# A change to a kernel

A Trainium2 kernel in raw Bass. Each change is traced through the code before it is run; then its result is given, and at the end why.

## The inputs

From the reference program:

~~~python
kernel_name = 'mk_xattn_ffn_d4_seqx_r8_d6fe4b'
~~~

The reference program's inputs, by name, type and shape:

~~~text
x: float32 [16, 56, 128]
ctx_1024: float32 [16, 1500, 128]
mask_BxS2_bk0: bool [16, 1500]
L0_xattn_Wq: float32 [128, 128]
L0_ffn_Wg: float32 [128, 8]
L0_ffn_bg: float32 [8]
L0_ffn_W1: float32 [8, 128, 512]
L0_ffn_b1: float32 [8, 512]
L0_ffn_W2: float32 [8, 512, 128]
L0_ffn_b2: float32 [8, 128]
L1_xattn_Wq1: float32 [128, 128]
L1_xattn_Wk1: float32 [128, 128]
L1_xattn_Wv1: float32 [128, 128]
L1_xattn_Wq2: float32 [128, 128]
L1_xattn_Wk2: float32 [128, 128]
L1_xattn_Wv2: float32 [128, 128]
L1_xattn_fc1_w: float32 [128, 128]
L1_xattn_fc1_b: float32 [128]
L1_xattn_fc2_w: float32 [128, 128]
L1_xattn_fc2_b: float32 [128]
L1_xattn_ln1_g: float32 [128]
L1_xattn_ln1_b: float32 [128]
L1_xattn_ln2_g: float32 [128]
L1_xattn_ln2_b: float32 [128]
L1_xattn_ln3_g: float32 [128]
L1_xattn_ln3_b: float32 [128]
L1_ffn_w_gate: float32 [384, 128]
L1_ffn_w_up: float32 [384, 128]
L1_ffn_w_down: float32 [128, 384]
L2_xattn_Wq: float32 [128, 1024]
L2_xattn_bq: float32 [1024]
L2_xattn_Wv: float32 [128, 1024]
L2_xattn_bv: float32 [1024]
L2_xattn_Wfc: float32 [1152, 128]
L2_xattn_bfc: float32 [128]
L2_xattn_gamma: float32 [128]
L2_xattn_beta: float32 [128]
L2_ffn_Win: float32 [128, 64]
L2_ffn_bin_: float32 [64]
L2_ffn_W1: float32 [64, 16]
L2_ffn_b1: float32 [64, 16]
L2_ffn_W2: float32 [64, 16]
L2_ffn_b2: float32 [64]
L2_ffn_Wout: float32 [64, 128]
L2_ffn_bout: float32 [128]
L3_xattn_W_Q: float32 [128, 128]
L3_xattn_b_Q: float32 [128]
L3_xattn_W_K: float32 [128, 128]
L3_xattn_b_K: float32 [128]
L3_xattn_W_V: float32 [128, 128]
L3_xattn_b_V: float32 [128]
L3_xattn_W_O: float32 [128, 128]
L3_xattn_b_O: float32 [128]
L3_ffn_router_w: float32 [128, 8]
L3_ffn_w1: float32 [8, 128, 512]
L3_ffn_b1: float32 [8, 512]
L3_ffn_w2: float32 [8, 512, 128]
L3_ffn_b2: float32 [8, 128]
L3_ffn_gamma: float32 [8, 128]
L3_ffn_beta: float32 [8, 128]
~~~

## The kernel

This version passes the check below. Parts that the changes do not touch are left out, as marked.

~~~python
from contextlib import ExitStack
import numpy as np
import concourse.bass as bass
from concourse import mybir
F32 = mybir.dt.float32
F32R = mybir.dt.float32r
I32 = mybir.dt.int32
U8 = mybir.dt.uint8
ALU = mybir.AluOpType
ACT = mybir.ActivationFunctionType
X_AXIS = mybir.AxisListType.X
XY_AXES = mybir.AxisListType.XY
BATCH, TOK, D = 16, 56, 128
PAIRS = BATCH // 2
HALF = 64
KEYS = 1500
CHUNK = 125
# ... lines 18 to 20 left out
BANK_KEYS = KEYS // BANKS
# ... lines 22 to 28 left out
GCHUNKS = FFN1 // 128
QBLOCK = 32
ROUND = 12582912.0
M2, INNER = 64, 16
NEG = -3.0e38
HALF_TOK = BATCH // 2 * TOK
# ... lines 35 to 37 left out
PART = CHUNKS // 2
# ... lines 39 to 45 left out
        self.eng, self.sem, self.n, self.base = eng, sem, 0, 0
# ... lines 47 to 50 left out
def settle(eng, passed):
    eng.sem_inc(passed, 1)
# ... lines 53 to 59 left out
def run_steps(eng, total, lag, unroll, step, peeled=0):
# ... lines 61 to 72 left out
class Stack:
# ... lines 74 to 76 left out
    def sem(self, ctx, name):
        sem = ctx.enter_context(self.nc.semaphore(f"{self.stage}_{name}"))
        if self.stage != "all":
            self.used.append(sem.num)
        return sem
# ... lines 82 to 94 left out
    def keep_busy(self, pe, bank, count):
        for _ in range(count):
            pe.matmul(self.PS[:, bank, 0:128], self.ident[:, :], self.ident[:, :], start=True, stop=True)
    def sb(self, ctx, name, shape, dt=F32):
        return ctx.enter_context(self.nc.sbuf_tensor(f"{self.stage}_{name}", shape, dt))
# ... lines 100 to 108 left out
    chain(v.scalar_tensor_tensor(out=out, in0=tt, scalar=2.25, in1=out, op0=ALU.add, op1=ALU.mult))
    chain(v.tensor_tensor(y2, out, out, ALU.mult))
    chain(v.tensor_tensor(tt, y2, far, ALU.mult))
    chain(v.scalar_tensor_tensor(out=y2, in0=tt, scalar=5.0 / 3.0, in1=tt, op0=ALU.add, op1=ALU.mult))
    chain(v.scalar_tensor_tensor(out=out, in0=y2, scalar=1.25, in1=out, op0=ALU.add, op1=ALU.mult))
def layer_norm(v, chain, dst, src, w, eps, ready=None):
    stats, mv, rstd, work = w
    for t in range(PAIRS):
        last = v.bn_stats(stats[:, t, :], src[:, t, :])
    chain(last)
    for t in range(PAIRS):
        last = v.bn_aggr(mv[:, t, :], stats[:, t, :])
# ... lines 121 to 123 left out
        last = v.tensor_scalar(dst[:, t, :], src[:, t, :], mv[:, t, 0:1], rstd[:, t:t + 1],
                               ALU.subtract, ALU.mult)
# ... lines 126 to 131 left out
class Kernel(Stack):
# ... lines 133 to 135 left out
    def setup(self):
        nc, t = self.nc, self.t
        self.stage = "init"
        with ExitStack() as ctx:
            zeroed, marked, x_in, step = (self.sem(ctx, n) for n in ("zeroed", "marked", "x_in", "step"))
            X, ident, blockm, valid, pick, rowmask, kidx, e_idx, ones = (
# ... lines 142 to 177 left out
            def _(sp):
                xv = t["x"].rearrange("(t two) q d -> two q t d", two=2)
                sp.wait_ge(zeroed, 1)
                for par in range(2):
                    sp.dma_start(X[HALF * par:HALF * par + TOK, :, :], xv[par]).then_inc(x_in, 16)
                sp.wait_ge(x_in, 32)
    def local_attention(self, stage, self_keys, load_ahead=None):
        nc, t = self.nc, self.t
        self.stage = stage
        X, XN, ident, blockm, PS = self.X, self.XN, self.ident, self.blockm, self.PS
        scale = 1.0 / np.sqrt(8.0) if self_keys else 1.0 / np.sqrt(float(D))
        with ExitStack() as ctx:
# ... lines 190 to 193 left out
            S = self.sb(ctx, "S", [128, PAIRS, 128])
# ... lines 195 to 230 left out
            def _(pe):
# ... lines 232 to 274 left out
                for k in range(2):
# ... lines 276 to 279 left out
                    mm.then_inc(z_ps, 1)
# ... lines 281 to 283 left out
            def _(act):
# ... lines 285 to 293 left out
                act.activation(S[:, :, :], S[:, :, :], ACT.Exp, scale=scale).then_inc(p_ready, 1)
# ... lines 295 to 301 left out
            def _(v):
# ... lines 303 to 337 left out
                v.wait_ge(z_ps, 2)
# ... lines 339 to 350 left out
    def moe(self, stage, final, ahead=(), home=None):
        nc, t = self.nc, self.t
        self.stage = stage
        X, XN, ident, PS = self.X, self.XN, self.ident, self.PS
        W1, W2 = (t["L3_ffn_w1"], t["L3_ffn_w2"]) if final else (t["L0_ffn_W1"], t["L0_ffn_W2"])
        B1 = t["b1T3"] if final else t["b1T0"]
        with ExitStack() as ctx:
# ... lines 358 to 370 left out
            add = self.sb(ctx, "add", [EXPERTS, D])
# ... lines 372 to 382 left out
            (w_in, g_in, h_zero, xn_ready, xt_ps, xt_in, lg_ps, l_ready, p_ready, g_ready, gt_ps, gt_in,
             add_ps, step) = (self.sem(ctx, n) for n in (
# ... lines 385 to 489 left out
            def _(act):
# ... lines 491 to 499 left out
                def experts(i):
                    for s in range(2):
                        for half in range(2):
                            if half == 0:
                                wait_for(act, w_used[1 - s], i + s)
                            for c in range(FCHUNKS):
                                act.wait_ge(h_ps, 16 * i + 8 * s + 4 * half + c + 1)
                                settle(act, self.passed)
                                act.activation(
                                    HT[:, c, 4 * half:4 * half + 4, :, 0:TOK].rearrange("p t a q -> p (t a) q"),
                                    PS[:, c, 0:HALF_TOK].rearrange("p (t q) -> p t q", q=TOK), ACT.Gelu,
                                    bias=b1[:, bass.ds(2 * i + s, 1), c]).then_inc(h_in[c], 1)
# ... lines 512 to 546 left out
            def _(v):
# ... lines 548 to 558 left out
                v.sem_inc(g_ready, 1)
# ... lines 560 to 562 left out
                def experts(i):
                    for s in range(2):
# ... lines 565 to 567 left out
                        if first:
# ... lines 569 to 573 left out
                            v.sem_inc(g_in, 1)
# ... lines 575 to 577 left out
                        if final:
# ... lines 579 to 581 left out
                            v.sem_inc(y_used[s], 1)
# ... lines 583 to 601 left out
                        else:
# ... lines 603 to 607 left out
                            v.sem_inc(y_used[s], 1)
                        assert chain.n == per_expert, chain.n
                expert_pairs(v, experts)
    def first_experts(self, ahead, l2):
        nc, t = self.nc, self.t
        self.stage = "l0f"
        X, XN, ident, PS = self.X, self.XN, self.ident, self.PS
        RING = 6
        with ExitStack() as ctx:
            XT = self.sb(ctx, "XT", [128, PAIRS, 128])
            acc = XT[:, :, :].rearrange("p t (a q) -> p (t a) q", a=2)
            piece = lambda at, n: l2.both[:, at:at + n]
# ... lines 620 to 631 left out
            add = self.sb(ctx, "add", [EXPERTS, D])
# ... lines 633 to 636 left out
            (w_in, xn_ready, xt_ps, xt_in, xth_in, xtl_in, lg_ps, l_ready, p_ready, g_ready, gt_ps, gt_in, add_ps,
             h_ps, h_in, hh_in, hl_in, y_ps, y_used, sum_in, x_ps, step) = (self.sem(ctx, n) for n in (
# ... lines 639 to 752 left out
            def _(act):
# ... lines 754 to 774 left out
                for i in range(2 * FCHUNKS * EXPERTS):
# ... lines 776 to 780 left out
                    if i == 2 * FCHUNKS - 1:
                        for k in range(2):
                            act.wait_ge(gt_ps, k + 1)
                            act.copy(GT[:, HALF_TOK * k:HALF_TOK * k + HALF_TOK].rearrange("p (b q) -> p b q", q=TOK),
# ... lines 785 to 801 left out
            def _(v):
                chain = Chain(v, step)
                layer_norm(v, chain, XN, X, ln, 1e-5, xn_ready)
# ... lines 805 to 812 left out
                v.sem_inc(g_ready, 1)
# ... lines 814 to 820 left out
                def weighed(e, half):
# ... lines 822 to 825 left out
                    v.tensor_tensor(wide(tmp), wide(PS[:, 4 + 2 * (e % 2) + half, 0:HALF_TOK]),
# ... lines 827 to 830 left out
                for e in range(EXPERTS):
# ... lines 832 to 836 left out
                    if e == 0:
                        chain(v.memset(acc[:, :, TOK:HALF], 0.0))
                        for half in range(2):
                            v.wait_ge(add_ps, half + 1)
                            v.tensor_copy(halves(half), wide(PS[:, 6 + half, 0:HALF_TOK])).then_inc(sum_in, 1)
# ... lines 842 to 844 left out
                for half in range(2):
                    v.wait_ge(x_ps, half + 1)
                    at = X[:, 4 * half:4 * half + 4, :]
                    chain(v.tensor_tensor(at, PS[:, half, :].rearrange("p (j m) -> p j m", m=128), at, ALU.add))
    def gates(self, v, chain, logits, lg, red, G, l_ready, p_ready, final, bias):
# ... lines 850 to 852 left out
        if bias is None:
            chain(v.tensor_copy(L, logits))
        else:
            chain(v.tensor_tensor(L, logits, bias[:, :].unsqueeze(1).to_broadcast(shape), ALU.add))
# ... lines 857 to 875 left out
    def layer_one(self, l2):
        t = self.t
        self.stage = "l1"
        with ExitStack() as whole:
            WQ = self.sb(whole, "WQ", [128, 3 * FFN1])
            ctx = whole.enter_context(ExitStack())
# ... lines 882 to 905 left out
    def cross_attention(self, w, col, row, gb, w_in, W, WQ, ffn_in, l2):
        nc, t = self.nc, self.t
        self.stage = "l1c"
        X, XN, ident, PS = self.X, self.XN, self.ident, self.PS
        scale = 1.0 / float(np.sqrt(8.0))
        with ExitStack() as ctx:
# ... lines 912 to 922 left out
            COUNT, LENGTH, TOP, BIAS, SUM, INV = range(6)
            (fold_ps, fold_in, xt_ps, xt_in, qt_ps, qt_in, xr_in, e_ps, cnt_in, len_ps, len_in,
             pad_in, top_in, p_in, pt_ps, pt_in, o_ps, o_in, step, ot_ps, ot_in, z_ps,
             n2_ready, h_ps, h_in, y_ps) = (self.sem(ctx, n) for n in (
                 "fold_ps", "fold_in", "xt_ps", "xt_in", "qt_ps", "qt_in", "xr_in", "e_ps", "cnt_in",
                 "len_ps", "len_in", "pad_in", "top_in", "p_in", "pt_ps", "pt_in", "o_ps",
                 "o_in", "step", "ot_ps", "ot_in", "z_ps", "n2_ready", "h_ps", "h_in", "y_ps"))
# ... lines 930 to 950 left out
            def _(pe):
# ... lines 952 to 963 left out
                def one(n, u, known):
# ... lines 965 to 975 left out
                    if live(known, 1, PAIRS):
                        pe.wait_ge(p_in, n)
                        for b in range(BANKS):
                            for j in range(4):
                                at = CHUNK * (4 * b + j)
                                mm = pe.transpose(PS[0:CHUNK, 3 * (1 - u) + b, 128 * j:128 * j + 128],
                                                  P[1 - u][:, at:at + CHUNK], ident[:, :])
# ... lines 983 to 1006 left out
                for k in range(2):
# ... lines 1008 to 1011 left out
                    mm.then_inc(z_ps, 1)
                self.keep_busy(pe, 0, 40)
# ... lines 1014 to 1028 left out
                self.keep_busy(pe, 2, 46)
            @block.scalar
            def _(act):
# ... lines 1032 to 1039 left out
                def one(n, u, known):
# ... lines 1041 to 1047 left out
                    if live(known, 0, PAIRS):
# ... lines 1049 to 1051 left out
                        act.activation(P[u][:, :], P[u][:, :], ACT.Exp, bias=small[:, BIAS, u:u + 1],
                                       scale=scale, accum_out=small[:, SUM, u:u + 1]).then_inc(p_in, 1)
# ... lines 1054 to 1061 left out
                for k in range(2):
                    act.wait_ge(h_ps, k + 1)
                    act.activation(flat(QT)[:, 512 * k:512 * k + 512], PS[:, 6 + k, :], ACT.Relu,
                                   bias=col[:, 0:1]).then_inc(h_in, 1)
            @block.vector
            def _(v):
                chain = Chain(v, step)
# ... lines 1069 to 1072 left out
                def one(n, u, known):
                    if live(known, 0, PAIRS):
# ... lines 1075 to 1094 left out
                        v.tensor_scalar(small[:, BIAS, u:u + 1], small[:, TOP, u:u + 1], -scale, None,
# ... lines 1096 to 1106 left out
                v.wait_ge(z_ps, 2)
# ... lines 1108 to 1112 left out
                v.sem_inc(n2_ready, 1)
# ... lines 1114 to 1119 left out
                chain(v.tensor_tensor(X[:, :, :], X[:, :, :], XN[:, :, :], ALU.add))
    def dequantised_weights(self, v, chain, W, WQ, wmax):
# ... lines 1122 to 1128 left out
        chain(v.tensor_scalar(WQ[:, :], WQ[:, :], ROUND, -ROUND, ALU.add, ALU.add))
# ... lines 1130 to 1141 left out
        b.both = both = self.sb(ctx, "cTs", [128, 2 * KEYS + 2 * HEADS * D], F32R)
# ... lines 1143 to 1148 left out
    def head_weights(self, ctx, b):
# ... lines 1150 to 1156 left out
        piece = lambda a, i, n: a[:, n * i:n * i + n]
        b.feats = [[piece(b.QP, i, KEYS) for i in (0, 1)], [piece(b.QP, i, KEYS) for i in (2, 3)],
                   [piece(spare, i, KEYS) for i in range(2)],
                   [b.cT[:, :], b.CH[:, :, :].rearrange("p h d -> p (h d)")[:, 0:KEYS]]]
        keys = b.QP[0:CHUNK, 2 * two:2 * two + 5 * part]
        b.keys = [[piece(keys, i, part) for i in (0, 1)], [piece(keys, i, part) for i in (2, 3)],
                  [piece(W3[0:CHUNK, :], i, part) for i in range(2)], [piece(keys, 4, part), b.c[:, :]]]
        b.bias, b.bo = self.sb(ctx, "bias", [HEADS // 2, 2, 128]), self.sb(ctx, "bo", [128, 1])
    def load_head_weights(self, sp, b):
# ... lines 1166 to 1169 left out
        for k, name in enumerate(("bq", "bv")):
            sp.dma_start(b.bias[:, k, :], t[f"L2_xattn_{name}"].rearrange("(i p) -> i p", p=128)
# ... lines 1172 to 1177 left out
    def load_keys(self, sp, b, n):
        s = n % SLOTS
        for par in range(2):
            keys = self.t["ctx_1024"][2 * n + par].rearrange("(c k) d -> k c d", k=CHUNK)
            for rows in (slice(0, EVEN), slice(EVEN, CHUNK)):
                sp.dma_start(b.keys[s][par][rows].rearrange("k (c d) -> k c d", d=D), keys[rows]
                             ).then_inc(b.keys_in[s], 16)
    def load_context(self, sp, b, n):
        one = bass.ds(n, 1)
        sp.dma_start(b.cT[:, :], self.t["ctxT"][one].rearrange("a d k -> d (a k)")).then_inc(b.raw_in, 16)
        sp.dma_start(b.c[:, :].rearrange("k (c d) -> k c d", d=D), self.t["ctx_1024"][one].rearrange(
            "a (c k) d -> k (a c) d", k=CHUNK)).then_inc(b.raw_in, 16)
    def quantised_ffn(self, WQ, l2):
        nc, t = self.nc, self.t
        self.stage = "l1q"
        X, XN, ident, PS = self.X, self.XN, self.ident, self.PS
        with ExitStack() as ctx:
            XT = self.sb(ctx, "XT", [128, 2, HALF_TOK])
            WT = self.sb(ctx, "WT", [128, 3 * GCHUNKS, 128])
# ... lines 1197 to 1218 stand in the diff
            def _(sp):
                self.load_context(sp, l2, 0)
# ... lines 1221 to 1226 stand in the diff
                def spread(n):
                    pe.wait_ge(top_in, n + 1)
                    pe.transpose(PS[:, 7, 0:128], red[:, n:n + 1].to_broadcast([128, 128]), ident[:, :]
                                 ).then_inc(top_ps, 1)
                def products(a, b, g, banks):
                    for i in range(4 * g, 4 * g + 4):
                        for odd in range(2):
                            rows = slice(HALF * odd, HALF * odd + HALF)
                            mm = pe.matmul(PS[:, banks[odd], 128 * (i % 4):128 * (i % 4) + 128], l2.W[a][rows, i, :],
                                           l2.W[b][rows, i, :], start=True, stop=True)
                            if i % 4 == 3:
                                mm.then_inc(b_ps, 1)
                for k in range(3):
                    for j in range(GCHUNKS):
                        at = FFN1 * k + 128 * j
                        mm = pe.transpose(PS[:, k, 128 * j:128 * j + 128], WQ[:, at:at + 128], ident[:, :])
# ... lines 1243 to 1248 left out
                pe.wait_ge(b_in, 1)
# ... lines 1250 to 1254 left out
                pe.wait_ge(b_in, 4)
                for i, b in enumerate(ORDER):
                    pe.wait_ge(xt_in, 1 + i // 3)
                    pe.matmul(PS[:, b, 0:HALF_TOK], WT[:, GCHUNKS + b // 2, :], XT[:, b % 2, :],
                              start=True, stop=True).then_inc(g_ps, 1)
                for i, b in enumerate(ORDER):
                    pe.wait_ge(g_in, i + 1)
                    pe.matmul(PS[:, b, 0:HALF_TOK], WT[:, b // 2, :], XT[:, b % 2, :],
# ... lines 1263 to 1266 left out
                products("wvT", "wo", 0, ORDER[0:2])
                spread(UQ)
                pe.wait_ge(u_in, 4)
                products("wvT", "wo", 1, ORDER[2:4])
                for k in range(2):
                    mm = pe.transpose(PS[:, 6, 8 * k:8 * k + 8], l2.bias[:, k, :], ident[0:8, 0:8])
                mm.then_inc(bias_ps, 1)
                spread(G2)
                pe.wait_ge(bias_in, 1)
                for i in range(HEADS // 2):
                    pe.matmul(PS[:, 6, 64 + 2 * i:66 + 2 * i], l2.W["wvT"][:, i, :], BD[:, i, :],
                              start=True, stop=True)
                for i in range(HEADS // 2):
                    mm = pe.matmul(PS[:, 6, 96:97], l2.W["wo"][:, i, :], bvT[:, i:i + 1],
                                   start=(i == 0), stop=(i == HEADS // 2 - 1))
# ... lines 1282 to 1294 stand in the diff
            def _(act):
                for k in range(3):
                    act.wait_ge(wt_ps, k + 1)
                    act.copy(WT[:, GCHUNKS * k:GCHUNKS * k + GCHUNKS, :].rearrange("p c m -> p (c m)"),
                             PS[:, k, 0:FFN1]).then_inc(wt_in, 1)
                four = lambda a, g: a.rearrange("p (i two d) -> p i two d", two=2, d=D)[
                    :, 4 * (g // 2):4 * (g // 2) + 4, g % 2, :]
                bank = lambda n: PS[:, n, :].rearrange("p (i d) -> p i d", d=D)
                for g in range(4):
                    act.wait_ge(b_ps, 2 * (g // 2) + 2)
                    act.copy(four(l2.BHh, g), bank(3 + g))
                    act.copy(four(BHf[:, :], g), bank(3 + g)).then_inc(b_in, 1)
                def joined(g, n):
                    act.wait_ge(b_ps, 4 + 2 * (g // 2) + 2)
                    act.copy(four(l2.CH[:, :, :].rearrange("p h d -> p (h d)"), g), bank(n)).then_inc(b_in, 1)
                for dst, ps, done in ((Gt, g_ps, g_in), (U, u_ps, u_in)):
                    for i, b in enumerate(ORDER):
                        act.wait_ge(ps, i + 1)
                        act.copy(part(dst, b), PS[:, b, 0:HALF_TOK]).then_inc(done, 1)
# ... lines 1314 to 1332 stand in the diff
                firsts = [0]
                def largest(n, src):
                    chain(v.tensor_reduce(red[:, n:n + 1], src, X_AXIS, ALU.max, apply_absolute_value=True))
                def scales(n, over=None):
                    v.wait_ge(top_ps, n + 1)
                    last = v.tensor_reduce(red[:, n:n + 1], PS[:, 7, 0:128], X_AXIS, ALU.max)
                    chain(last)
                    if over is not None:
                        chain(v.tensor_scalar(red[:, n:n + 1], red[:, n:n + 1], sc[:, over, 0:1], None, ALU.mult))
                    chain(v.tensor_scalar(sc[:, n, 0:1], red[:, n:n + 1], 1.0 / 32767.0, 1e-12, ALU.mult, ALU.max))
                    chain(v.reciprocal(sc[:, n, 1:2], sc[:, n, 0:1]))
                    if over is not None:
                        chain(v.tensor_scalar(sc[:, n, 1:2], sc[:, n, 1:2], sc[:, over, 0:1], None, ALU.mult))
                def rounded(a, n, done):
                    return v.tensor_scalar(a, a, sc[:, n, 1:2], ROUND, ALU.mult, ALU.add).then_inc(done, 1)
                def low_products(g):
                    v.wait_ge(b_in, 2 * (g // 2) + 2)
                    v.tensor_tensor(l2.BHl[:, 512 * g:512 * g + 512], BHf[:, 512 * g:512 * g + 512],
                                    l2.BHh[:, 512 * g:512 * g + 512], ALU.subtract).then_inc(bl_in, 1)
                layer_norm(v, chain, XN, X, ln, 1e-5)
# ... lines 1353 to 1355 left out
                low_products(0)
                scales(XQ)
                for k in range(2):
                    rounded(XN[:, 4 * k:4 * k + 4, :].rearrange("p t d -> p (t d)"), XQ, x_ready)
                for k in range(2):
                    v.wait_ge(xt_ps, k + 1)
                    v.tensor_scalar(XT[:, k, :].rearrange("p (b q) -> p b q", q=TOK),
                                    PS[:, 1 + 2 * k, :].rearrange("p (b q) -> p b q", q=HALF)[:, :, 0:TOK],
                                    -ROUND, sc[:, XQ, 0:1], ALU.add, ALU.mult).then_inc(xt_in, 1)
                def part_maxima(n, a, done):
                    for i, b in enumerate(ORDER):
# ... lines 1367 to 1370 left out
                def chunk_maxima(n, a, before):
                    for j in range(GCHUNKS):
                        v.wait_ge(prod_in, before + j + 1)
                        last = v.tensor_reduce(most[:, n, j:j + 1], chunk(a, j), X_AXIS, ALU.max,
# ... lines 1375 to 1378 left out
                def quantised(a, n, done=None):
                    for i in range(GCHUNKS + 1):
                        if i < GCHUNKS:
                            rounded(chunk(a, i), n, first_in)
                        if i > 0:
                            v.wait_ge(first_in, firsts[0] + i)
                            last = v.tensor_scalar(chunk(a, i - 1), chunk(a, i - 1), -ROUND, sc[:, n, 0:1],
                                                   ALU.add, ALU.mult)
                            if done is not None:
                                last.then_inc(done, 1)
                            else:
                                last.then_inc(step, 1)
                                chain.n += 1
                    firsts[0] += GCHUNKS
                part_maxima(GQ, Gt, g_in)
                top_of(GQ, 6)
                low_products(1)
                scales(GQ)
                quantised(Gt, GQ, sig_ready)
# ... lines 1398 to 1409 stand in the diff
                    v.scalar_tensor_tensor(out=chunk(Gt, j), in0=chunk(SG, j), scalar=1.0 / 65536.0,
# ... lines 1411 to 1418 stand in the diff
                for j in range(GCHUNKS):
                    v.wait_ge(u2_in, j + 1)
# ... lines 1421 to 1442 stand in the diff
        with ExitStack() as whole:
            inner = whole.enter_context(ExitStack())
            b.cc = self.sb(inner, "cc", [CHUNK, 2, CHUNKS, 2, D], F32R)
            b.high_in, b.split = self.sem(inner, "high_in"), self.sem(inner, "split")
            heads = lambda g: b.QP[:, :].rearrange("p (b h q) -> p b h q", b=BATCH, h=HEADS)[
                :, 8 * g:8 * g + 8]
            tokens = lambda g: b.XT[:, 4 * g:4 * g + 4, :].rearrange("p t (a q) -> p (t a) q", a=2)[
                :, :, 0:TOK]
            self.project_heads(b, heads)
            self.attend(b)
            inner.close()
            self.combine_halves(b, heads, tokens)
    def project_heads(self, b, heads):
        nc, t = self.nc, self.t
        self.stage = "l2fold"
        X, XN, ident, PS = self.X, self.XN, self.ident, self.PS
        scale = 1.0 / float(np.sqrt(64.0))
        with ExitStack() as ctx:
            XTh, XTl = (self.sb(ctx, n, [128, PAIRS, 128], F32R) for n in ("XTh", "XTl"))
            ln = self.norm_scratch(ctx)
            xn_ready, xt_ps, xt_in, xtl_in, q_ps, q_in, ql_in, step = (self.sem(ctx, n) for n in (
                "xn_ready", "xt_ps", "xt_in", "xtl_in", "q_ps", "q_in", "ql_in", "step"))
# ... lines 1465 to 1467 left out
            def _(pe):
                self.keep_busy(pe, 0, 30)
# ... lines 1470 to 1474 left out
                for n in range(2 * HEADS):
# ... lines 1476 to 1479 left out
                    h, q = n // 2, PS[:, 4 + n % 4, 0:HALF_TOK]
# ... lines 1481 to 1485 left out
            def queries(n):
                dst = heads(n % 2)[:, :, n // 2, :]
                src = PS[:, 4 + n % 4, 0:HALF_TOK].rearrange("p (b q) -> p b q", q=TOK)
                return dst, src
            @block.scalar
            def _(act):
# ... lines 1492 to 1498 left out
                for n in range(0, 2 * HEADS, 2):
                    act.wait_ge(q_ps, n + 1)
                    dst, src = queries(n)
                    act.activation(dst, src, ACT.Identity, bias=b.cq[:, n // 2:n // 2 + 1], scale=scale
# ... lines 1503 to 1517 left out
            def _(v):
                chain = Chain(v, step)
                layer_norm(v, chain, XN, X, ln, 1e-5, xn_ready)
# ... lines 1521 to 1524 left out
                for n in range(1, 2 * HEADS, 2):
                    v.wait_ge(q_ps, n + 1)
                    dst, src = queries(n)
                    v.tensor_scalar(dst, src, scale, b.cq[:, n // 2:n // 2 + 1], ALU.mult, ALU.add
                                    ).then_inc(ql_in, 1)
    def attend(self, b):
# ... lines 1531 to 1535 left out
        ident, PS = self.ident, self.PS
        with ExitStack() as ctx:
            PT = self.sb(ctx, "PT", [CHUNK, CHUNKS, 4, 2, 128], F32R)
            PLACE = (0, 1, 2, 3, 0, 1, 2, 3, 1, 0, 2, 1, 3, 2)
# ... lines 1540 to 1550 left out
            UNROLL = 2 * BT
# ... lines 1552 to 1557 left out
            def piece(u):
                r = (u - 3) % BT
                if r == BT - 1:
                    return 3, 1, range(CHUNKS)
                return (3, 2, range(CHUNKS // 2)) if r % 2 == 0 else (4, 2, range(CHUNKS // 2, CHUNKS))
# ... lines 1563 to 1572 left out
            def _(g):
# ... lines 1574 to 1584 left out
                def split_query(n, m):
                    if not (isinstance(n, int) and n < 2):
                        g.wait_ge(e_ps, n - 1)
                    at = bass.ds(n * 128, 128)
                    chain(g.tensor_copy(QH[m % 2][:, :], QP[:, at]))
                    settle(g, self.passed)
                    g.tensor_tensor(QL[m % 2][:, :], QP[:, at], QH[m % 2][:, :], ALU.subtract).then_inc(q_in, 1)
# ... lines 1592 to 1608 left out
            def _(pe):
                def one(n, u, known):
# ... lines 1611 to 1624 left out
                    if live(known, 1, TILES):
                        pe.wait_ge(pn_in, n)
                        for g in range(BANKS):
                            for j in range(4):
                                at = CHUNK * (4 * g + j)
                                mm = pe.transpose(PS[0:CHUNK, 3 * s1 + g, 128 * j:128 * j + 128],
                                                  P[s1][:, at:at + CHUNK], ident[:, :])
                            mm.then_inc(pt_ps, 1)
                    back, size, chunks = piece(u)
                    if live(known, back, TILES):
# ... lines 1635 to 1647 left out
                        for k in chunks:
                            first, last = k == 0, k == CHUNKS - 1
                            if size == 1:
                                at = PLACE[a]
                                pe.matmul(out, cc[:, slot, k, 0, :],
                                          PT[:, k, at, :, :].rearrange("k h r -> k (h r)"),
                                          start=first, stop=False)
                                mm = pe.matmul(out[:, 0:128], cc[:, slot, k, 1, :], PT[:, k, at, 0, :],
# ... lines 1656 to 1670 left out
            def _(act):
# ... lines 1672 to 1677 left out
                def one(n, u, known):
# ... lines 1679 to 1688 left out
                    if live(known, 0, TILES):
# ... lines 1690 to 1694 left out
                        act.activation(Pv, PS[:, 3 * s:3 * s + 3, 0:BANK_KEYS], ACT.Exp,
                                       bias=neg[:, s:s + 1], accum_out=total[:, s:s + 1]).then_inc(p_in, 1)
                    back, size, chunks = piece(u)
# ... lines 1698 to 1715 left out
            def _(v):
                def one(n, u, known):
# ... lines 1718 to 1723 left out
                    if live(known, 1, TILES):
                        at = PLACE[(u - 1) % UNROLL]
                        for g in range(BANKS):
                            v.wait_ge(hi_in, 3 * n - 2 + g)
                            v.tensor_tensor(PT[:, 4 * g:4 * g + 4, at, 1, :],
                                            PS[0:CHUNK, 3 * s1 + g, :].rearrange("k (c r) -> k c r", r=128),
                                            PT[:, 4 * g:4 * g + 4, at, 0, :], ALU.subtract
# ... lines 1731 to 1737 left out
                    back, size, chunks = piece(u)
# ... lines 1739 to 1747 left out
    def combine_halves(self, b, heads, tokens):
# ... lines 1749 to 1751 left out
        X, XN, ident, PS = self.X, self.XN, self.ident, self.PS
        JJ, HP = INNER // 2, PAIRS // 2
        with ExitStack() as ctx:
# ... lines 1755 to 1766 left out
            S = self.sb(ctx, "S", [128, PAIRS * 128])
            H = self.sb(ctx, "H", [128, JJ, PAIRS * 128])
            stats, mv, rstd, work = self.norm_scratch(ctx)
            (gb_in, w_in, padded, xb_in, zt_ps, zt_in, z_ps, xn_ready, xt_ps, xt_in, s_ps, s_in, wo_in, c_ps, c_in,
             yt_ps, yt_in, y_ps, step) = (self.sem(ctx, n) for n in (
                 "gb_in", "w_in", "padded", "xb_in", "zt_ps", "zt_in", "z_ps", "xn_ready", "xt_ps", "xt_in", "s_ps",
                 "s_in", "wo_in", "c_ps", "c_in", "yt_ps", "yt_in", "y_ps", "step"))
# ... lines 1774 to 1779 left out
            def _(sp):
                for k, name in ((1, "beta"), (0, "gamma")):
                    sp.dma_start(gb[:, k, :], t["L2_xattn_" + name].partition_broadcast(128)).then_inc(gb_in, 16)
                for par in range(2):
                    rows = slice(M2 * par, M2 * par + M2)
                    sp.dma_start(win[:, par, :], t["L2_ffn_Win"]).then_inc(w_in, 16)
                    sp.dma_start(bin_[rows, :], t["L2_ffn_bin_"].unsqueeze(1)).then_inc(w_in, 16)
                    sp.dma_start(wout[rows, :], t["L2_ffn_Wout"]).then_inc(w_in, 16)
                    for k, name in enumerate(("W1", "b1", "W2")):
                        sp.dma_start(cols[rows, k, :], t[f"L2_ffn_{name}_halves"][par]).then_inc(w_in, 16)
# ... lines 1790 to 1792 left out
            def _(g):
                g.wait_ge(gb_in, 32)
                g.tensor_tensor(X[:, :, :], X[:, :, :], gb[:, 1, :].unsqueeze(1).to_broadcast([128, PAIRS, D]),
                                ALU.add).then_inc(xb_in, 1)
            @block.tensor
            def _(pe):
                def heads_joined(k, some):
                    z = PS[:, k, 0:HALF_TOK]
# ... lines 1801 to 1811 left out
                def joined(k):
                    pe.wait_ge(zt_in, k + 1)
                    turned(2 + k, lambda j: ZT[:, 8 * k + 2 * j:8 * k + 2 * j + 2, :].rearrange("p a q -> p (a q)"),
                           z_ps)
# ... lines 1816 to 1847 left out
            def _(act):
                def joined(k):
                    act.wait_ge(zt_ps, k + 1)
                    act.activation(ZT[:, 8 * k:8 * k + 8, 0:TOK],
                                   PS[:, k, 0:HALF_TOK].rearrange("p (b q) -> p b q", q=TOK), ACT.Identity,
                                   bias=cout[:, 0:1]).then_inc(zt_in, 1)
                def units(k):
# ... lines 1855 to 1857 left out
                    act.activation(S[:, cols_of(k)], PS[:, 5, :], ACT.Identity, bias=bin_[:, 0:1]).then_inc(s_in, 1)
                    act.wait_ge(s_in, k + 1)
                    for j in range(JJ):
                        act.activation(H[:, j, cols_of(k)], S[:, cols_of(k)], ACT.Relu, bias=cols[:, 1, j:j + 1],
                                       scale=cols[:, 0, j:j + 1]).then_inc(h_in[k], 1)
# ... lines 1863 to 1876 left out
            def _(v):
# ... lines 1878 to 1887 left out
                def joined(k):
                    v.wait_ge(z_ps, k + 1)
                    z = tiles(2 + k)
                    moments(k, z)
                    for j in range(HP):
                        at = HP * k + j
# ... lines 1894 to 1896 left out
                    for j in range(HP):
                        at = HP * k + j
# ... lines 1899 to 1901 left out
                def features(k):
                    moments(k, X[:, HP * k:HP * k + HP, :])
                    for j in range(HP):
                        at = HP * k + j
# ... lines 1906 to 1921 left out
                for k in range(2):
                    v.wait_ge(y_ps, k + 1)
                    at = X[:, HP * k:HP * k + HP, :]
# ... lines 1925 to 1927 left out
    def small_head_attention(self):
        t = self.t
        self.stage = "l3"
        with ExitStack() as whole:
# ... lines 1932 to 1934 left out
            wos_in = self.sem(whole, "wos_in")
            self.attend_sets(OC, cout, WOS, wos_in)
            self.join_sets(OC, cout, WOS)
    def attend_sets(self, OC, cout, WOS, wos_in):
        nc, t = self.nc, self.t
        self.stage = "l3att"
        X, XN, ident, PS = self.X, self.XN, self.ident, self.PS
        scale = 1.0 / float(np.sqrt(8.0))
        GROUPS = BATCH * SETS
        LAG, UNROLL = 5, 2 * SETS
# ... lines 1945 to 1949 left out
        with ExitStack() as ctx:
# ... lines 1951 to 1960 left out
            BM = self.sb(ctx, "BM", [96, SETS])
# ... lines 1962 to 1991 left out
            blank, bk_in, wv_in, row_in = (self.sem(ctx, n) for n in ("blank", "bk_in", "wv_in", "row_in"))
# ... lines 1993 to 2052 left out
            def project_values(pe, s, i, bank):
                for j in range(4):
                    at = CHUNK * (4 * i + j)
# ... lines 2056 to 2059 left out
            def _(pe):
# ... lines 2061 to 2085 left out
                def one(n, u, known):
# ... lines 2087 to 2090 left out
                    def rows(places):
                        s = u // SETS
                        for p in places:
# ... lines 2094 to 2105 left out
                            elif p == 2:
                                pe.wait_ge(blank, 1)
# ... lines 2108 to 2111 left out
                    def turned(part):
# ... lines 2113 to 2119 left out
                        for k in range(PART):
# ... lines 2121 to 2125 left out
                            at = CHUNK * (PART * part + k)
# ... lines 2127 to 2129 left out
                    def maxima():
                        if known is None or known >= 3:
                            pe.wait_ge(o_in, n - 2)
                        if known == 1:
                            pe.wait_ge(blank, 1)
# ... lines 2135 to 2195 left out
            def high_keys(act, b, s, i, bank):
                act.wait_ge(k_ps, b * BANKS + i + 1)
                act.activation(kh[s][:, BANK_KEYS * i:BANK_KEYS * i + BANK_KEYS], PS[:, bank, 0:BANK_KEYS],
                               ACT.Identity, bias=bk[:, 0:1]).then_inc(kh_in, 1)
# ... lines 2200 to 2206 left out
            def _(act):
# ... lines 2208 to 2211 left out
                act.activation(maskf[:, :], mask8[:, :], ACT.Identity, accum_out=some[:, 0:1]).then_inc(maskf_in, 1)
# ... lines 2213 to 2258 left out
            def _(g):
# ... lines 2260 to 2268 left out
                for r in range(3):
                    rows = BM[32 * r:32 * r + 32, :]
# ... lines 2271 to 2276 left out
                g.sem_inc(cleared, 1)
# ... lines 2278 to 2309 left out
            def _(v):
                chain = Chain(v, step)
                def low_keys(b, s, i, bank):
                    at = slice(BANK_KEYS * i, BANK_KEYS * i + BANK_KEYS)
                    v.wait_ge(kh_in, b * BANKS + i + 1)
                    v.scalar_tensor_tensor(out=kl[s][:, at], in0=PS[:, bank, 0:BANK_KEYS], scalar=bk[:, 0:1],
                                           in1=kh[s][:, at], op0=ALU.add, op1=ALU.subtract).then_inc(kl_in, 1)
# ... lines 2317 to 2327 left out
                v.tensor_scalar(fcol[:, :], PS[:, 0, 0:BATCH], scale, None, ALU.mult).then_inc(fcol_in, 1)
# ... lines 2329 to 2338 left out
                v.memset(PS[:, OUT, 0:TOK], 0.0).then_inc(blank, 1)
# ... lines 2340 to 2381 left out
    def join_sets(self, OC, cout, WOS):
        nc = self.nc
        self.stage = "l3comb"
        X, ident, PS = self.X, self.ident, self.PS
        with ExitStack() as ctx:
            ZT = self.sb(ctx, "ZT", [128, BATCH, HALF])
            zeroed, zt_ps, zt_in, z_ps, step = (
                self.sem(ctx, n) for n in ("zeroed", "zt_ps", "zt_in", "z_ps", "step"))
# ... lines 2390 to 2394 left out
            def _(pe):
# ... lines 2396 to 2401 left out
                for h in range(2):
# ... lines 2403 to 2407 left out
                    mm.then_inc(z_ps, 1)
            @block.scalar
            def _(act):
                for h in range(2):
                    act.wait_ge(zt_ps, h + 1)
                    act.activation(ZT[:, 8 * h:8 * h + 8, 0:TOK],
                                   PS[:, 4 + h, 0:HALF_TOK].rearrange("p (b q) -> p b q", q=TOK), ACT.Identity,
                                   bias=cout[:, 0:1]).then_inc(zt_in, 1)
            @block.vector
            def _(v):
                for h in range(2):
                    v.wait_ge(z_ps, h + 1)
                    at = X[:, 4 * h:4 * h + 4, :]
                    v.tensor_tensor(at, PS[:, 6 + h, :].rearrange("p (j m) -> p j m", m=128), at, ALU.add
                                    ).then_inc(step, 1)
                v.wait_ge(step, 2)
    def store(self):
        nc = self.nc
        self.stage = "store"
        with ExitStack() as ctx:
# ... lines 2428 to 2430 left out
            def _(sp):
                ov = self.out.rearrange("(t two) q d -> two q t d", two=2)
                for par in range(2):
                    sp.dma_start(ov[par], self.X[HALF * par:HALF * par + TOK, :, :]).then_inc(stored, 16)
# ... lines 2435 to 2440 left out
        k.X, k.XN = k.sb(ctx, "X", [128, PAIRS, D]), k.sb(ctx, "XN", [128, PAIRS, D])
# ... lines 2442 to 2445 left out
        k.PS = ctx.enter_context(nc.psum_tensor("PS", [128, 8, 512], F32))
# ... lines 2447 to 2495 left out
~~~

## The check

Each version is built for the chip and then run in the instruction-level simulator with its race detector on. The run must end, and the outputs must be finite and agree with the reference within bounds. A version can fail by a data race, a semaphore race, a deadlock, NaN or inf, wrong values, a read of memory that it has not written, or a refusal by the build. The simulator fills memory that was never written with NaN and refuses most reads of bytes that still belong to an earlier tile.

## Change 1, to the kernel above

~~~diff
--- before.py
+++ after.py
@@ -1197,22 +1197,24 @@
             U, Gt, SG = (self.sb(ctx, n, [128, GCHUNKS, 2, HALF_TOK]) for n in ("U", "G", "SG"))
             BHf = l2.QP[:, 0:HEADS * D]
             BD, bvT = self.sb(ctx, "BD", [128, HEADS // 2, 2]), self.sb(ctx, "bvT", [128, HEADS // 2])
-            minus = self.sb(ctx, "minus", [128, 1])
+            minus, plus = (self.sb(ctx, n, [128, 1]) for n in ("minus", "plus"))
             most = self.sb(ctx, "most", [128, 5, 6])
             red = self.sb(ctx, "red", [128, 5])
             sc = self.sb(ctx, "sc", [128, 5, 2])
             ln = self.norm_scratch(ctx)
             (wt_ps, wt_in, x_ready, xt_ps, xt_in, top_in, top_ps, u_ps, u_in, g_ps, g_in, sig_ready, sig_in,
              first_in, u1_in, u2_in, o1_in, o_ready, z_ps, x_in, step, blank, b_ps, b_in, bl_in, bias_ps,
-             bias_in, cb_ps, prod_in, later_in) = (self.sem(ctx, n) for n in (
+             bias_in, cb_ps, prod_in, later_in, sg_in, uq_ready) = (self.sem(ctx, n) for n in (
                  "wt_ps", "wt_in", "x_ready", "xt_ps", "xt_in", "top_in", "top_ps", "u_ps", "u_in", "g_ps",
                  "g_in", "sig_ready", "sig_in", "first_in", "u1_in", "u2_in", "o1_in", "o_ready", "z_ps", "x_in",
-                 "step", "blank", "b_ps", "b_in", "bl_in", "bias_ps", "bias_in", "cb_ps", "prod_in", "later_in"))
+                 "step", "blank", "b_ps", "b_in", "bl_in", "bias_ps", "bias_in", "cb_ps", "prod_in", "later_in", "sg_in",
+                 "uq_ready"))
             block = ctx.enter_context(nc.Block())
             ORDER = (0, 2, 4, 1, 3, 5)
             part = lambda a, b: a[:, b // 2, b % 2, :]
             chunk = lambda a, j: a[:, j, :, :].rearrange("p g q -> p (g q)")
-            half = lambda a, g: a[:, :, g, :]
+            piece = lambda n: U[:, :, n // 2, QUARTER * (n % 2):QUARTER * (n % 2) + QUARTER]
+            QUARTER = HALF_TOK // 2
             XQ, GQ, UQ, G2, OQ = range(5)
             scale = 1.0 / float(np.sqrt(64.0))
             @block.sync
@@ -1221,6 +1223,7 @@
             @block.gpsimd
             def _(g):
                 g.memset(BD[:, :, :], 0.0)
+                g.memset(plus[:, :], ROUND)
                 g.memset(minus[:, :], -ROUND).then_inc(blank, 1)
             @block.tensor
             def _(pe):
@@ -1282,13 +1285,14 @@
                 mm.then_inc(cb_ps, 1)
                 spread(OQ)
                 pe.wait_ge(b_in, 8)
-                for k in range(2):
-                    pe.wait_ge(later_in if k else o_ready, 1)
-                    for p in range(8):
+                self.keep_busy(pe, ORDER[2], 12)
+                for n in range(4):
+                    pe.wait_ge(later_in if n % 2 else o_ready, n // 2 + 1)
+                    for p in range(4 * (n % 2), 4 * (n % 2) + 4):
                         rows = slice(HALF * (p % 2), HALF * (p % 2) + TOK)
                         for j in range(GCHUNKS):
-                            mm = pe.matmul(PS[rows, 3 * k, 128 * (p // 2):128 * (p // 2) + 128],
-                                           U[:, j, k, TOK * p:TOK * p + TOK], WT[:, 2 * GCHUNKS + j, :],
+                            mm = pe.matmul(PS[rows, 3 * (n // 2), 128 * (p // 2):128 * (p // 2) + 128],
+                                           U[:, j, n // 2, TOK * p:TOK * p + TOK], WT[:, 2 * GCHUNKS + j, :],
                                            start=(j == 0), stop=(j == GCHUNKS - 1))
                     mm.then_inc(z_ps, 1)
             @block.scalar
@@ -1314,19 +1318,28 @@
                 for j in range(GCHUNKS):
                     act.wait_ge(sig_ready, j + 1)
                     act.activation(chunk(SG, j), chunk(Gt, j), ACT.Sigmoid).then_inc(sig_in, 1)
+                act.wait_ge(blank, 1)
+                for j in range(GCHUNKS):
+                    act.wait_ge(sig_in, j + 1)
+                    act.activation(chunk(SG, j), chunk(SG, j), ACT.Identity, scale=65536.0, bias=plus[:, 0:1]
+                                   ).then_inc(sg_in, 1)
                 for g in range(4):
                     joined(g, ORDER[g])
-                act.wait_ge(blank, 1)
                 act.wait_ge(bias_ps, 1)
                 for k in range(2):
                     rows = slice(HALF * k, HALF * k + HALF)
                     act.copy(BD[rows, :, k], PS[rows, 6, 0:8])
                 act.copy(bvT[:, :], PS[:, 6, 8:16]).then_inc(bias_in, 1)
+                act.wait_ge(uq_ready, 1)
+                for j in range(GCHUNKS):
+                    act.activation(chunk(U, j), chunk(U, j), ACT.Identity, scale=sc[:, UQ, 1:2], bias=plus[:, 0:1]
+                                   ).then_inc(u1_in, 1)
                 for j in range(GCHUNKS):
                     act.wait_ge(u1_in, j + 1)
                     act.activation(chunk(U, j), chunk(U, j), ACT.Identity, bias=minus[:, 0:1]).then_inc(u2_in, 1)
-                act.wait_ge(o1_in, 1)
-                act.activation(half(U, 0), half(U, 0), ACT.Identity, bias=minus[:, 0:1]).then_inc(o_ready, 1)
+                for n in (0, 2):
+                    act.wait_ge(o1_in, n + 1)
+                    act.activation(piece(n), piece(n), ACT.Identity, bias=minus[:, 0:1]).then_inc(o_ready, 1)
             @block.vector
             def _(v):
                 chain = Chain(v, step)
@@ -1398,12 +1411,10 @@
                 part_maxima(UQ, U, u_in)
                 top_of(UQ, 6)
                 low_products(2)
+                scales(UQ)
+                v.sem_inc(uq_ready, 1)
                 for j in range(GCHUNKS):
-                    v.wait_ge(sig_in, j + 1)
-                    last = v.tensor_scalar(chunk(SG, j), chunk(SG, j), 65536.0, ROUND, ALU.mult, ALU.add)
-                chain(last)
-                scales(UQ)
-                for j in range(GCHUNKS):
+                    v.wait_ge(sg_in, j + 1)
                     last = v.tensor_scalar(chunk(SG, j), chunk(SG, j), -ROUND, 65535.0, ALU.add, ALU.min)
                 chain(last)
                 for j in range(GCHUNKS):
@@ -1411,8 +1422,7 @@
                                            in1=chunk(Gt, j), op0=ALU.mult, op1=ALU.mult).then_inc(prod_in, 1)
                 chunk_maxima(G2, Gt, 0)
                 top_of(G2, GCHUNKS)
-                for j in range(GCHUNKS):
-                    rounded(chunk(U, j), UQ, u1_in)
+                low_products(3)
                 scales(G2)
                 quantised(Gt, G2)
                 v.wait_ge(step, chain.base + chain.n)
@@ -1421,22 +1431,26 @@
                     v.tensor_tensor(chunk(U, j), chunk(Gt, j), chunk(U, j), ALU.mult).then_inc(prod_in, 1)
                 chunk_maxima(OQ, U, GCHUNKS)
                 top_of(OQ, GCHUNKS)
-                low_products(3)
                 v.wait_ge(cb_ps, 1)
                 v.tensor_scalar(l2.cq[:, :], PS[:, 6, 64:64 + HEADS], scale, None, ALU.mult)
                 v.tensor_tensor(l2.cout[:, :], PS[:, 6, 96:97], l2.bo[:, :], ALU.add).then_inc(bl_in, 1)
                 scales(OQ, UQ)
-                for k in range(2):
-                    rounded(half(U, k), OQ, o1_in)
-                v.wait_ge(o1_in, 2)
-                v.tensor_scalar(half(U, 1), half(U, 1), -ROUND, None, ALU.add).then_inc(later_in, 1)
-                for k in range(2):
-                    v.wait_ge(z_ps, k + 1)
-                    at = X[:, 4 * k:4 * k + 4, :]
-                    v.scalar_tensor_tensor(out=at, in0=PS[:, 3 * k, :].rearrange("p (j m) -> p j m", m=128),
-                                           scalar=sc[:, OQ, 0:1], in1=at, op0=ALU.mult, op1=ALU.add
+                def whole(n):
+                    v.wait_ge(o1_in, n + 1)
+                    v.tensor_scalar(piece(n), piece(n), -ROUND, None, ALU.add).then_inc(later_in, 1)
+                rounded(piece(0), OQ, o1_in)
+                rounded(piece(1), OQ, o1_in)
+                whole(1)
+                rounded(piece(2), OQ, o1_in)
+                rounded(piece(3), OQ, o1_in)
+                whole(3)
+                for n in range(4):
+                    v.wait_ge(z_ps, n + 1)
+                    at = X[:, 2 * n:2 * n + 2, :]
+                    v.scalar_tensor_tensor(out=at, in0=PS[:, 3 * (n // 2), 256 * (n % 2):256 * (n % 2) + 256].rearrange(
+                        "p (j m) -> p j m", m=128), scalar=sc[:, OQ, 0:1], in1=at, op0=ALU.mult, op1=ALU.add
                                            ).then_inc(x_in, 1)
-                v.wait_ge(x_in, 2)
+                v.wait_ge(x_in, 4)
                 v.wait_ge(bl_in, 5)
     def head_attention(self, b):
         self.stage = "l2"
~~~

### Trace

1. The hunks, in order.
- Declarations: `plus` [128,1]; semaphores `sg_in`, `uq_ready`; `half` goes; `piece(n)` and `QUARTER` = 448//2 = 224 arrive.
- gpsimd: memset of `plus` ahead of `minus`.
- tensor: `keep_busy` on bank `ORDER[2]` = 4, 12 matmuls; the output product becomes four steps n over banks 0,0,3,3, each with one `z_ps` increment.
- scalar: rounding of SG (`sg_in`); the `blank` wait moves earlier; the first rounding of U moves here (`uq_ready`, `u1_in`); pieces 0 and 2 are finished here (`o_ready`).
- vector: `scales(UQ)` moves ahead of the SG work; the SG rounding and U rounding leave; `low_products(3)` moves earlier; `rounded`/`whole` work on pieces; the residual is added in four parts, `x_in` to 4.

2. Is `plus` written before ACT reads it? `g.memset(plus[:, :], ROUND)` precedes the memset of `minus` that increments `blank`. The Trainium skill's GPSIMD reference says an instruction completes only when all eight cores are done, and each core takes its shares in order. `act.wait_ge(blank, 1)` therefore covers BD, `plus` and `minus`, and it stands before the first use of `plus`.

3. SG. ACT writes the sigmoid with `sig_in`, waits `sig_in` j+1 (1, 2, 3, as GCHUNKS is 3), then computes 65536*SG + ROUND in place with `sg_in`. The vector engine waits `sg_in` j+1, subtracts ROUND and takes the minimum. `sg_in` 3 implies the three sigmoids had already read Gt, so the later write of `chunk(Gt, j)` is ordered. The product with 65536 is exact, so the rounding gives the same integer as before. A float scale and a [128,1] bias are legal for ACT.

4. U's first rounding. `scales(UQ)` ends in `chain(v.reciprocal(...))`, then `v.sem_inc(uq_ready, 1)`. The body of Chain is left out. A bare sequencer increment would be unsafe without a wait; the use in `quantised`, where the manual form pairs `then_inc(step, 1)` with `chain.n += 1` and a later wait on `chain.base + chain.n`, points to a counted wait inside `chain`. The maxima over U were chained through `top_of` earlier, so their reads end before ACT overwrites U. `u1_in` is now raised only by ACT, 1 to 3, and the next loop waits 1, 2, 3 before subtracting ROUND. The vector engine waits `u2_in` j+1 before multiplying. `sc[:, UQ, 1:2]` is not rewritten by `scales(OQ, UQ)`, which writes row OQ.

5. Can the new order deadlock? The vector engine's `scales(UQ)` needs `spread(UQ)`, which follows `products(..., 0, ...)` on PE and needs `top_in` 3, raised before it. PE then waits `u_in` 4, raised by ACT before the sigmoids. `spread(G2)` needs the vector maxima, which need `sg_in`, which needs only `sig_ready` and `blank`. ACT's `joined` needs `b_ps` 6 and 8, both issued before `spread(G2)`. ACT's `uq_ready` wait needs nothing later. No cycle appears in the printed lines.

6. `low_products(3)` waits `b_in` 4, the four copies before any `joined`. It still raises `bl_in` once: 4 + 1 = 5, matching `v.wait_ge(bl_in, 5)`. One fewer `chain(last)` lowers `chain.n` with `step`, as the count is dynamic.

7. Is bank 4 free for `keep_busy`? Its last readers are the ACT copy of U's part and `joined(2, ORDER[2])`. `pe.wait_ge(b_in, 8)` comes before it, and that count is reached only after the fourth `joined`. Nobody reads the filler afterwards in the printed lines of this stage. Bank 4 is clear.

8. Pieces. n=0 is half 0, tokens 0:224, p = 0..3; n=1 is p = 4..7 with tokens 224:448; n=2 and n=3 repeat that for half 1. `o1_in` runs 1, 2, 3, 4. ACT waits 1 and 3 for pieces 0 and 2; `whole(1)` waits 2 and `whole(3)` waits 4. PE waits `o_ready` 1, `later_in` 1, `o_ready` 2, `later_in` 2, each covering exactly the piece it reads.

9. Placement of results. n=1 writes bank 0, columns 256:512; the residual reads `PS[:, 0, 256:512]` into X pairs 2:4. n=3 writes bank 3, columns 256:512, and goes to pairs 6:8. Values agree. Each p's group is closed before the next `start=True`, so cleared has_written bits lose no sum.

10. Does anything keep PE out of a bank while the vector engine reads it? Before, each bank was filled whole and then read: `z_ps` k+1 meant bank 3*k was finished. Now `z_ps` 1 means only bank 0's first half is done. The vector engine passes `v.wait_ge(z_ps, 1)` and reads bank 0, columns 0:256, on all 128 partitions. PE's n=1 step writes bank 0, columns 256:512, on rows 0:56 and 64:120, after waiting only for `later_in` 1. That was raised by `whole(1)`, before the residual read. No semaphore runs from the read to n=1 or from n=1 to the read.

11. Could timing hide it? For bank 0, the vector engine first does pieces 2 and 3 and `whole(3)`, so n=1 may be over. For bank 3, PE starts n=3 after n=2 once `later_in` is 2. `whole(3)` raised that before the vector engine reached any `z_ps` wait. At `z_ps` 3 PE goes straight on to 12 matmuls into bank 3, and the vector engine may begin reading `PS[:, 3, 0:256]` at the same moment. The Trainium skill's PSUM page says a TensorE write and a VectorE read of one bank and quadrant collide even at disjoint columns, and tells the author to guard by bank and quadrant. The quadrants are shared here.

12. Weighing. SG, U, counts, values and waits all close. What remains is the unordered pair in banks 0 and 3, clearest at `z_ps` 3 against the n=3 matmuls. Bytes do not overlap, so a detector that compares bytes only would stay silent. The forecast is a data race by PSUM bank conflict, with real doubt over that granularity.

Verdict before the run: it fails with a data race (chance of passing: 39 in 100).

### Result

The version failed with a data race.

~~~text
PsumBankConflict: PSUM bank conflict (core 0): DVE READ(PS) and the earlier PE WRITE(PS) both use PSUM bank 0, partitions 0-31, and nothing orders them: the earlier instruction is PE instruction #1319 and engine DVE is only synchronized with PE instructions through #1310.
Prior Instruction I-3359 :  PE Matmult out=[dt.float32@PS_set+384:[[4096, 56], [1, 128]]] in=[dt.float32@l1q_WT_set+1024:[[1152, 128], [1, 128]], dt.float32@l1q_U_set+2128:[[2688, 128], [1, 56]]] start_tensor_calc=False stop_tensor_calc=True tile_size=(128, 64) tile_position=(0, 0) 
Current Instruction I-3671 : DVE TensorScalarPtr wait:S[l1q_z_ps]>=1 out=[dt.float32@all_X_set:[[1024, 128], [1, 256]]] in=[dt.float32@PS_set:[[4096, 128], [1, 256]], dt.float32@l1q_sc_set+8:[[10, 128], [1, 1]], dt.float32@all_X_set:[[1024, 128], [1, 256]]] op0=AluOpType.mult reverse0=False op1=AluOpType.add reverse1=False apply_transpose=False is_tensor_scalar_addr=False is_scalar_tensor_tensor=True is_tensor_tensor_scan=False negate_second_output=False  update:S[l1q_x_in]++1
~~~

## Trying a fix

Steps 10 and 11 found this. I-3671 is the vector residual read of `PS` at `l1q_z_ps` 1; I-3359, PE #1319, writes bank 0 from column 384, in n=1. DVE is synchronized with PE only through #1310. Banks 0 and 3 both need both steps finished.

~~~diff
--- before.py
+++ after.py
@@ -1446,5 +1446,5 @@
                 whole(3)
                 for n in range(4):
-                    v.wait_ge(z_ps, n + 1)
+                    v.wait_ge(z_ps, 2 * (n // 2) + 2)
                     at = X[:, 2 * n:2 * n + 2, :]
                     v.scalar_tensor_tensor(out=at, in0=PS[:, 3 * (n // 2), 256 * (n % 2):256 * (n % 2) + 256].rearrange(
~~~

The residual parts now wait for `z_ps` 2, 2, 4, 4, so each bank is complete before its first read; meanwhile PE may fill bank 3 while bank 0 is read, which is a different bank. PE still makes four increments and waits for nothing that follows these reads, so no deadlock arises. Pieces, filler and the moved rounding stay as changed. The small remaining risk is a fault later in the stage that the first one hid. Chance of passing: 93 in 100.

The patched version passed the check.

The pass confirms that waits for `z_ps` 2, 2, 4, 4 order every residual read after both steps of its bank; the patched version was not run on a chip. The patch cures the fault. It gives up adding the first half of bank 0 or 3 while PE fills the other half; the pieces, the filler and the moved rounding stay, and no run tested any of them alone.

## Why change 1 failed

The rule that decides is bank × quadrant, stated by the message and by the Trainium skill's PSUM page; disjoint columns do not separate the two accesses.

Before the change, one `z_ps` increment covered each whole bank, so no later matmul of the loop entered a bank being read.

By the PSUM page a chip does not arbitrate such an overlap: it raises PSUM_COLLISION and can return wrong data whenever the two accesses coincide (not run).

The trace in hindsight. Step 10 decided it. The message names bank 0, one of the two banks that it found. Step 12's doubt, whether the detector compares only bytes, is settled: it objects at bank and partitions 0-31. Step 4 inferred the left-out body of `Chain` and the unseen lines of `top_of`. Step 7's filler in bank 4 also stands in the patched version.

To carry over. When a PSUM result is split so that its reader starts on the first part, check whether the producer's next part goes to the same bank and quadrant with nothing ordering that write against the read.
